# A change to a kernel

A Trainium2 kernel in raw Bass. Each change is traced through the code before it is run; then its result is given, and at the end why.

## The inputs

From the reference program:

~~~python
kernel_name = 'mk_prb_d1_jaxref_r4_5f0852'
~~~

The reference program's inputs, by name, type and shape:

~~~text
L0_attn_x: float32 [4, 512, 1024]
L0_attn_Wq: float32 [1024, 1024]
L0_attn_bq: float32 [1024]
L0_attn_Wk: float32 [1024, 1024]
L0_attn_bk: float32 [1024]
L0_attn_Wv: float32 [1024, 1024]
L0_attn_bv: float32 [1024]
L0_attn_Wo: float32 [1024, 1024]
L0_attn_bo: float32 [1024]
L0_ffn_gate_q: int32 [3584, 1024]
L0_ffn_gate_s: float32 [3584, 8]
L0_ffn_up_q: int32 [3584, 1024]
L0_ffn_up_s: float32 [3584, 8]
L0_ffn_down_q: int32 [1024, 3584]
L0_ffn_down_s: float32 [1024, 28]
~~~

## The kernel

This version passes the check below. Parts that the changes do not touch are left out, as marked.

~~~python
from contextlib import ExitStack
import numpy as np
import concourse.bass as bass
from concourse import mybir
F32 = mybir.dt.float32
F16 = mybir.dt.float16
I32 = mybir.dt.int32
ALU = mybir.AluOpType
ACT = mybir.ActivationFunctionType
AX_X = mybir.AxisListType.X
P = 128
HI, LO = 0, 1
BANK = 512
def build(nc, x_in, Wq, bq, Wk, bk, Wv, bv, Wo, bo, gate_q, gate_s, up_q, up_s, down_q, down_s, out):
    B, S, H = x_in.shape
    T = B * S
    KT = H // P
    DH = 32
    NH = H // DH
    TG = P // DH
    GROUPS = P // TG
    INTER = gate_q.shape[0]
    NI = INTER // P
    TT = T // P
    HALF = T // 2
    CHUNK = T // 4
    CT = CHUNK // P
    EPS = 1e-5
    THRESH = 0.001
    INV_SQRT_D = float(np.float32(1.0 / np.sqrt(DH)))
    W_SCALE = 64.0
    W_UNSCALE = 1.0 / W_SCALE
# ... lines 33 to 35 left out
    ctx_dram = nc.dram_tensor("ctx_scratch", [TT, P, TG, 2, KT, GROUPS], F16).ap()
    xt_dram = nc.dram_tensor("xt_scratch", [TT, P, 2, KT, P], F16).ap()
    with ExitStack() as whole:
        def sem(name):
            return whole.enter_context(nc.semaphore(name))
        def sb(stack, name, shape, dt):
            return stack.enter_context(nc.sbuf_tensor(name, shape, dt))
        ident32 = sb(whole, "ident32", [P, P], F32)
        ident16 = sb(whole, "ident16", [P, P], F16)
        bias_o = sb(whole, "bias_o", [P, KT], F32)
        psum = whole.enter_context(nc.psum_tensor("banks", [P, 8, BANK], F32))
        with ExitStack() as st:
# ... lines 48 to 53 left out
            stats = sb(st, "stats", [P, 2, 6], F32)
            ln_small = sb(st, "ln_small", [P, 8], F32)
            sums = sb(st, "sums", [P, 3, GROUPS], F32)
            with ExitStack() as s1:
                w_rows = sb(s1, "w_rows", [P, 4, H], F32)
# ... lines 59 to 66 left out
        LOWER = 74 * 1024
        lower = sb(whole, "lower", [P, LOWER // 4], F32)
        acc = sb(whole, "acc", [P, 2, KT, HALF], F32)
        xt = sb(whole, "xt", [P, TT, 2, KT, P], F16)
        gate_scale = sb(whole, "gate_scale", [P, NI, KT], F32)
        up_scale = sb(whole, "up_scale", [P, NI, KT], F32)
        down_scale = sb(whole, "down_scale", [P, KT, NI], F32)
        def carve(*wanted):
            at, views = 0, []
            for shape, dt in wanted:
                n = int(np.prod(shape))
                words = n // 2 if dt == F16 else n
                view = lower[:, at:at + words]
# ... lines 80 to 94 left out
        const_mem = sem("const_mem")
        const_ready = sem("const_ready")
        w_loaded = [sem(f"w_loaded{k}") for k in range(4)]
        w_turned = sem("w_turned")
        w_hi = sem("w_hi")
        w_lo = sem("w_lo")
        bias_loaded = sem("bias_loaded")
        bias_turned = sem("bias_turned")
        x_loaded = sem("x_loaded")
        ln_stats = sem("ln_stats")
        ln_mv = sem("ln_mv")
        ln_var = sem("ln_var")
        ln_std = sem("ln_std")
        ln_rstd = sem("ln_rstd")
        xn_ready = sem("xn_ready")
        x_turned = sem("x_turned")
        x_hi = sem("x_hi")
        x_lo = sem("x_lo")
        xt_stored = sem("xt_stored")
        unit_done = sem("unit_done")
        unit_copied = sem("unit_copied")
        unit_hi = sem("unit_hi")
        unit_lo = sem("unit_lo")
        k_turned = sem("k_turned")
        p_turned = [sem(f"p_turned{k}") for k in range(4)]
        batch_done = sem("batch_done")
        batch_out = [sem("batch_out_act"), sem("batch_out_dve")]
        s_done = sem("s_done")
        s_out = sem("s_out")
        row_max = sem("row_max")
        shifted = sem("shifted")
        exp_done = sem("exp_done")
        mask_done = sem("mask_done")
        sum_done = sem("sum_done")
        recip_done = sem("recip_done")
        norm_done = sem("norm_done")
        p_hi = sem("p_hi")
        p_lo = sem("p_lo")
        pv_done = sem("pv_done")
        ctx_hi = sem("ctx_hi")
        ctx_lo = sem("ctx_lo")
        ctx_stored = sem("ctx_stored")
        scales_loaded = sem("scales_loaded")
        xt_loaded = sem("xt_loaded")
        wo_loaded = [sem(f"wo_loaded{k}") for k in range(2)]
        wo_turned = sem("wo_turned")
        wo_hi = sem("wo_hi")
        wo_lo = sem("wo_lo")
        ctx_loaded = [sem(f"ctx_loaded{k}") for k in range(2)]
        proj_done = sem("proj_done")
        proj_out = sem("proj_out")
        q_loaded = [sem(f"q_loaded{k}") for k in range(3)]
        q_conv = [sem(f"q_conv{k}") for k in range(3)]
        q_ready = [sem(f"q_ready{k}") for k in range(3)]
        gu_done = sem("gu_done")
        gu_first = sem("gu_first")
        gu_added = sem("gu_added")
        silu_done = sem("silu_done")
        h_done = sem("h_done")
        h_hi = sem("h_hi")
        h_lo = sem("h_lo")
        down_done = sem("down_done")
        down_copied = sem("down_copied")
        down_added = sem("down_added")
        tail_done = sem("tail_done")
        tail_added = sem("tail_added")
        res_loaded = [sem(f"res_loaded{k}") for k in range(4)]
        y_stored = sem("y_stored")
        anchors = sem("anchors")
        def anchor(eng):
            eng.sem_inc(anchors, 1)
        block = whole.enter_context(nc.Block())
        GATE, UP, DOWN = 0, 1, 2
        Q, K, V = 0, 1, 2
        STEPS = [["S0"], ["S1"], ["S2"], ["S3"], ["X"], ["T4"], ["T5"], [], [], ["T6"], ["T7"], [], ["R0"], ["R1"],
                 ["R2"], ["R3"], ["V0"], ["V1"], [], ["V2"], ["V3"], [], [], []]
        QUARTERS = len(STEPS)
        STATS_AT, ROOT_AT, NORM_AT, SHIFT_AT, EXP_AT, MASK_AT, DIVIDE_AT, P_AT = 0, 2, 2, 3, 5, 7, 7, 8
        LAST_UNITS = (QUARTERS - 2) // 2
        def walk(eng, first, body):
            first()
            body(1)
            with eng.Fori(2, TT - 1) as i:
                body(i)
            body(TT - 1)
            body(TT)
        NEXT_NORM = 18
        def opening(weights, first_x, quarter, next_norm, next_x):
            first_x()
            for w in range(4):
                weights(w)
            for w in range(4, 3 * KT):
                weights(w)
                quarter(w - 4)
                if w == NEXT_NORM:
                    next_norm()
                if w == NEXT_NORM + 2:
                    next_x()
            for s in range(3 * KT - 4, 3 * KT):
                quarter(s)
        def steps_of(i, s):
            for name in STEPS[s]:
                kind, n = name[0], int(name[1:] or 0)
                if kind == "X":
                    if not isinstance(i, int) or i + 1 < TT:
                        yield kind, n
                elif kind == "R":
                    if projects(i):
                        yield kind, n
                else:
                    yield kind, n
        def wo_half(part, n2):
            n, k = n2 // 2, 4 * (n2 % 2)
            return wo_t[:, part, k:k + 4, n * P:(n + 1) * P]
        def wo_bank():
            return psum[:, 1, :].rearrange("p (k r) -> p k r", r=P)
        def output_bank(n):
            return n % 2 if n > KT else 0
        def projects(i):
            return not (isinstance(i, int) and i == TT)
        def wait_pos(eng, s, value):
            if not isinstance(value, int) or value > 0:
                eng.wait_ge(s, value)
        BATCH_BANK = 2
        def pair(n):
            return psum[:, 4 + 2 * n:6 + 2 * n, :].rearrange("p b c -> p (b c)")
        def rows_landed(w):
            return 16 * (w // 4 + 1) + 48 * max(0, w // 4 + 1 - 2 * KT // 4)
        def weight_pair(w):
            n = (4, 6, 2)[w % 3]
            return psum[:, n:n + 2, :].rearrange("p b c -> p (b c)")
        def batch_bank(m):
            return psum[:, BATCH_BANK + m % 2, :].bitcast(F16)
        def s_pair(k):
            return k % 2
        def v_pair(k):
            return (k + 1) % 2
        def block_of(k, r):
            src = pair(v_pair(k)).rearrange("p (g r a b) -> p r b a g", r=TG, a=KT, b=TG)
            return src[r * DH:(r + 1) * DH, r, :, :, :]
        def context_block(k, r, part):
            return ctx_parts[r * DH:(r + 1) * DH, :, part, :, 8 * k:8 * k + 8]
        def unit_view(u):
            return unit32[:, u % 2, :].rearrange("p (h d) -> p h d", d=DH)
        def stack_view(u, part):
            mat, x0 = u // 2, (u % 2) * (NH // 2)
            places = ((0, 1) if part == HI else (2, 3)) if mat == 0 else ((0, 2) if part == HI else (1, 3))
            return [stacks[:, mat, x0:x0 + NH // 2, n * DH:(n + 1) * DH] for n in places]
        k_turns = turned[:, K, :].rearrange("p (x t) -> p x t", t=P)
        def batch_matrix(m):
            return Q if m < 4 else V
        def batch_dest(eng, j, m):
            if batch_matrix(m) == Q:
                wait_pos(eng, s_done, j * 4)
            else:
                wait_pos(eng, pv_done, j * 4)
            return turned[:, batch_matrix(m), :].rearrange("p (t x) -> p t x", x=NH)\
                [:, :, 8 * (m % 4):8 * (m % 4) + 8]
        def batch_source(m):
            return batch_bank(m).rearrange("p (x t) -> p t x", t=P)
        FIRST_DOWN = 16
        EARLY = 16 - FIRST_DOWN // 2
        def downs(t, idx):
            if idx % 2:
                return
            if idx >= FIRST_DOWN and has_prev(t):
                yield 1, (idx - FIRST_DOWN) // 2
            if idx < FIRST_DOWN and not (isinstance(t, int) and t < 2):
                yield 2, EARLY + idx // 2
        def by_dve(d):
            return d % 4 == 0
        def slow_rank(d):
            return d - d // 4 - 1
        SLOTS = []
# ... lines 269 to 272 left out
        GU_SLOT = {unit: n for n, (kind, unit) in enumerate(SLOTS) if kind == "gu"}
        DOWN_SLOT = {unit: n for n, (kind, unit) in enumerate(SLOTS) if kind == "down"}
        def in_use(t, slot):
            kind, unit = SLOTS[slot]
            return kind == "gu" or not isinstance(t, int) or t >= 2 or (t == 1 and unit >= FIRST_DOWN)
        def is_first(slot):
            kind, unit = SLOTS[slot]
            return kind == "gu" and unit // 2 % 8 == 0
        def units_made(t, slot):
            before = (0, 32)[t] if isinstance(t, int) and t < 2 else 36 * t - 6
            return before + sum(in_use(t, n) for n in range(slot + 1))
        def adds_made(t, slot):
            before = (0, 28)[t] if isinstance(t, int) and t < 2 else 32 * t - 6
            return before + sum(in_use(t, n) and not is_first(n) for n in range(slot + 1))
        def has_prev(t):
            return not (isinstance(t, int) and t == 0)
        def has_next(t):
            return not (isinstance(t, int) and t == NI - 1)
        OUT = -1
        LEAD = 11
        TAIL = [(NI - 2, d) for d in range(EARLY, 16)] + [(NI - 1, d) for d in range(LEAD)]
        for d in range(LEAD, 16):
            TAIL += [(OUT, d - LEAD), (NI - 1, d)]
        TAIL += [(OUT, u) for u in range(16 - LEAD, TT)]
        def by_pool(item):
            return item[1] % 3 == 1 if item[0] == OUT else item[1] in (1, 3, 6, 9, 11, 14)
        TAIL_FROM = 12 * (NI - 2) + 6
        TAIL_POOL = [item for item in TAIL if by_pool(item)]
        TAIL_FAST = [item for item in TAIL if not by_pool(item)]
        def made_by(items, half):
            return 1 + max(n for n, (t, d) in enumerate(items) if t == NI - 1 and d // 8 == half)
        CONV_DOWN, CONV_GATE, CONV_UP = 7, 21, 27
        HI_AT0, HI_AT1 = 3, 13
        POOL_AT = {0: ("h", 0), 4: ("l", 0), 10: ("h", 1), 18: ("l", 1)}
        def gu_pair(n):
            return psum[:, 2 * n:2 * n + 2, :].rearrange("p b c -> p (b c)")
        def turned_weights(mat, t):
            if mat == DOWN:
                return down_t[:, :, :, :].rearrange("p a k o -> p (a k o)")[:, bass.ds((t % 2) * KT * P, KT * P)]
            return gu_t[:, mat, :, :].rearrange("p k o -> p (k o)")
        h_flat = h_parts.rearrange("p a b c d -> p (a b c d)")
        def h_part(t, half, part):
            return h_flat[:, bass.ds((t % 2) * (4 * HALF) + (half * 2 + part) * HALF, HALF)]
        def tiles(eng, body):
            body(0)
            body(1)
            with eng.Fori(2, NI - 1) as t:
                body(t)
            body(NI - 1)
        @block.tensor
        def _(pe):
            mm, turn = nc.tensor.matmul, nc.tensor.transpose
            pe.wait_ge(const_ready, 2)
            def weights(w):
                pe.wait_ge(w_loaded[w % 4], rows_landed(w))
                wait_pos(pe, w_hi, w - 2)
                wait_pos(pe, w_lo, w - 2)
                for k in range(KT):
                    last = turn(weight_pair(w)[:, k * P:(k + 1) * P], w_rows[:, w % 4, k * P:(k + 1) * P],
                                ident32[:])
                last.then_inc(w_turned, 1)
            def project(i, s):
# ... lines 335 to 347 left out
            def batch(j, m):
                mat = batch_matrix(m)
                if m % 4 == 0:
                    pe.wait_ge(unit_lo, j * 6 + (2 * mat + 2))
                wait_pos(pe, batch_out[m % 2], j * 4 + m // 2)
                for n in range(8):
                    last = turn(batch_bank(m)[:, n * P:(n + 1) * P], stacks[:, mat, 8 * (m % 4) + n, :], ident16[:])
                last.then_inc(batch_done, 1)
# ... lines 356 to 381 left out
            def first_quarter(s):
                pe.wait_ge(w_hi, 4 * (s // 4) + 4)
                pe.wait_ge(w_lo, 4 * (s // 4) + 4)
                project(0, s)
            def turn_wo(n2):
                n, half = n2 // 2, n2 % 2
                pe.wait_ge(wo_loaded[n % 2], 16 * (n // 2 + 1))
                if n2 == 0:
                    pe.wait_ge(unit_copied, TT * 6)
                else:
                    pe.wait_ge(wo_hi, n2)
                    pe.wait_ge(wo_lo, n2)
                for k in range(4):
                    last = turn(psum[:, 1, k * P:(k + 1) * P],
                                wo_rows[:, n % 2, (4 * half + k) * P:(4 * half + k + 1) * P], ident32[:])
                last.then_inc(wo_turned, 1)
            def output_unit(n, ks):
# ... lines 399 to 432 left out
            def first_tile():
                opening(weights, lambda: None, first_quarter, lambda: None, lambda: None)
                for m in range(4):
                    batch(0, m)
# ... lines 437 to 439 left out
            def pair_free(t, slot):
                tile_of, before = (t, slot - 3) if slot >= 3 else (t - 1, slot + 33)
                if slot < 3 and not has_prev(t):
                    return
                if not in_use(tile_of, before):
                    before -= 3
                if is_first(before):
                    unit = SLOTS[before][1]
                    pe.wait_ge(gu_first, tile_of * 4 + (2 * (unit // 16) + unit % 2 + 1))
                else:
                    pe.wait_ge(gu_added, adds_made(tile_of, before))
            def gate_up(t, idx):
                mat, g, half = idx // 16, idx // 2 % 8, idx % 2
                slot = GU_SLOT[idx]
                if idx in (0, 16):
                    pe.wait_ge(q_ready[mat], 16 * t + 16)
                pair_free(t, slot)
                for c in range(2):
                    for part in (HI, LO):
                        last = mm(psum[:, 2 * (slot % 3) + c, :], gu_t[:, mat, g, :],
                                  xt[:, (2 * half + c) * CT:(2 * half + c + 1) * CT, part, g, :],
                                  start=(part == HI), stop=(part == LO))
                last.then_inc(gu_done, 1)
            def down_fast(t, back, idx, d):
                slot = DOWN_SLOT[idx]
                down_operands(t - back, d)
                pair_free(t, slot)
                down_half(2 * (slot % 3), t - back, d, 0)
                down_half(2 * (slot % 3) + 1, t - back, d, 1).then_inc(gu_done, 1)
            def down_operands(t, d):
                if d == 0:
                    pe.wait_ge(q_ready[DOWN], 16 * t + 16)
                if d % 8 == 0:
                    pe.wait_ge(h_lo, t * 2 + (d // 8 + 1))
            def down_half(bank, t, d, c):
                half, ho = d // 8, d % 8
                weights = down_t[:, :, :, :].rearrange("p a k o -> p (a k o)")
                for part in (HI, LO):
                    at = (t % 2) * (4 * HALF) + ((half * 2 + part) * HALF + c * BANK)
                    last = mm(psum[:, bank, :], weights[:, bass.ds((t % 2) * (KT * P) + ho * P, P)],
                              h_flat[:, bass.ds(at, BANK)], start=(part == HI), stop=(part == LO))
                return last
            def down(t, d, n):
                down_operands(t, d)
                for c in range(2):
                    wait_pos(pe, down_copied, 2 * n + (c - 1))
                    down_half(6 + c, t, d, c).then_inc(down_done, 1)
            pe.wait_ge(proj_out, 4 * KT)
            pe.wait_ge(ctx_lo, TT * 4)
            pe.wait_ge(xt_loaded, 4 * 16)
            def tile(t):
                for idx in range(32):
                    gate_up(t, idx)
                    for back, d in downs(t, idx):
                        if by_dve(d):
                            down_fast(t, back, idx, d)
                        else:
                            down(t - back, d, 12 * (t - back) + slow_rank(d))
            tiles(pe, tile)
            pe.wait_ge(q_ready[DOWN], 16 * NI)
            fast = slow = 0
            def turn_out(u, pair_at, done, halves):
                for k in range(KT):
                    last = turn(psum[:, pair_at + k // 4, (k % 4) * P:(k % 4 + 1) * P],
                                acc[:, u // 8, k, (u % 8) * P:(u % 8 + 1) * P], ident32[:])
                    if k == KT - 1 or (halves and k == KT // 2 - 1):
                        last.then_inc(done, 1)
            for t, d in TAIL:
                pool_n = TAIL_FROM + slow
                if t == OUT and d % 8 == 0:
                    pe.wait_ge(down_added, 2 + TAIL_FROM + made_by(TAIL_POOL, d // 8))
                    pe.wait_ge(tail_added, made_by(TAIL_FAST, d // 8))
                if by_pool((t, d)):
                    if t == OUT:
                        pe.wait_ge(down_copied, 2 * pool_n)
                        turn_out(d, 6, down_done, True)
                    else:
                        down(t, d, pool_n)
                    slow += 1
                else:
                    if fast < 3:
                        pe.wait_ge(gu_added, adds_made(NI - 1, 33 + fast))
                    else:
                        pe.wait_ge(tail_added, fast - 2)
                    if t == OUT:
                        turn_out(d, 2 * (fast % 3), tail_done, False)
                    else:
                        down_operands(t, d)
                        down_half(2 * (fast % 3), t, d, 0)
                        down_half(2 * (fast % 3) + 1, t, d, 1).then_inc(tail_done, 1)
                    fast += 1
        @block.scalar
        def _(act):
            run = nc.scalar.activation
            def weights(w):
                act.wait_ge(w_turned, w + 1)
                run(wt[:, w // KT, HI, :, (w % KT) * P:(w % KT + 1) * P],
                    weight_pair(w).rearrange("p (k r) -> p k r", r=P), ACT.Copy,
                    scale=W_SCALE).then_inc(w_hi, 1)
            def root(i):
                act.wait_ge(ln_var, i + 1)
                run(ln_small[:, 3:4], ln_small[:, 2:3], ACT.Sqrt).then_inc(ln_std, 1)
            def x_part(i):
                act.wait_ge(xn_ready, i + 1)
                wait_pos(act, x_turned, i * 16)
                run(x_parts[:, HI, :], x_tile[:], ACT.Copy).then_inc(x_hi, 1)
            def unit_part(i, u):
                act.wait_ge(unit_copied, i * 6 + (u + 1))
                if u // 2 == K:
                    wait_pos(act, k_turned, i * 16)
                elif not isinstance(i, int) or i:
                    act.wait_ge(batch_done, i * 8 + (2 * (u // 2) - 4))
                dst, src = stack_view(u, HI), unit_view(u)
                for n in range(2):
                    last = run(dst[n], src, ACT.Copy)
                last.then_inc(unit_hi, 1)
            def batch_copy(j, m):
                act.wait_ge(batch_done, j * 8 + (m + 1))
                dst = batch_dest(act, j, m)
                run(dst, batch_source(m), ACT.Copy).then_inc(batch_out[0], 1)
            def scores_out(j, k):
                act.wait_ge(s_done, j * 4 + (k + 1))
                if k == 0:
                    wait_pos(act, mask_done, j)
                src = pair(s_pair(k)).rearrange("p (g h r) -> p g r h", r=TG, h=NH)
                for r in range(TG):
                    last = run(s_c[r * DH:(r + 1) * DH, 8 * k:8 * k + 8, :],
                               src[r * DH:(r + 1) * DH, :, r, :], ACT.Copy, scale=INV_SQRT_D)
                last.then_inc(s_out, 1)
            def exponentials(j):
                act.wait_ge(shifted, j + 1)
                run(p_c[:], p_c[:], ACT.Exp).then_inc(exp_done, 1)
            def prob_hi(j, q):
                if q == 0:
                    act.wait_ge(norm_done, j + 1)
                wait_pos(act, p_turned[q], j * 16)
                for n in range(2):
                    last = run(p_stack[:, 8 * q:8 * q + 8, n, :], p_c[:, 8 * q:8 * q + 8, :], ACT.Copy)
                last.then_inc(p_hi, 1)
            def head_products_hi(j, k):
                act.wait_ge(pv_done, j * 4 + (k + 1))
                if k == 0:
                    wait_pos(act, ctx_stored, j * 64)
                for r in range(TG):
                    last = run(context_block(k, r, HI), block_of(k, r), ACT.Copy)
                last.then_inc(ctx_hi, 1)
            def wo_part(n2):
                act.wait_ge(wo_turned, n2 + 1)
                if n2 == 0:
                    act.wait_ge(unit_done, 6 * TT)
                run(wo_half(HI, n2), wo_bank(), ACT.Copy, scale=W_SCALE).then_inc(wo_hi, 1)
            def output_out(n):
                c, ho = n // KT, n % KT
                act.wait_ge(proj_done, n + 1)
                run(acc[:, c // 2, ho, (c % 2) * CHUNK:(c % 2 + 1) * CHUNK]
                    .rearrange("p (t g r) -> p t g r", g=GROUPS, r=TG),
                    psum[:, output_bank(n), :].rearrange("p (t r g) -> p t g r", r=TG, g=GROUPS), ACT.Identity,
                    bias=bias_o[:, ho:ho + 1], scale=W_UNSCALE).then_inc(proj_out, 1)
            def tile_2(i):
                for s in range(QUARTERS):
                    if not projects(i):
                        if s < 2 * KT:
                            wo_part(s)
                        if s > 2 and s % 2:
                            output_out(s // 2 - 1)
                    for kind, n in steps_of(i, s):
                        if kind == "X":
                            x_part(i + 1)
                        elif kind == "R" and n % 2 == 0:
                            batch_copy(i, n)
                        elif kind == "T" and n % 2 == 0:
                            batch_copy(i - 1, n)
                        elif kind == "S":
                            scores_out(i - 1, n)
                        elif kind == "V":
                            head_products_hi(i - 1, n)
                    if s == ROOT_AT and (not isinstance(i, int) or i + 1 < TT):
                        root(i + 1)
                    if s == EXP_AT:
                        exponentials(i - 1)
                    if s == P_AT:
                        for q in range(4):
                            prob_hi(i - 1, q)
                    if s % 4 == 3 and projects(i):
                        unit_part(i, s // 4)
            root(0)
            def first_quarter(s):
                if s % 4 == 0 and s:
                    unit_part(0, s // 4 - 1)
                if s == QUARTERS - 1:
                    unit_part(0, 5)
            def first_tile():
                opening(weights, lambda: x_part(0), first_quarter, lambda: root(1), lambda: x_part(1))
                batch_copy(0, 0)
                batch_copy(0, 2)
            walk(act, first_tile, tile_2)
            def conv(mat, t):
                act.wait_ge(q_loaded[mat], t * 16 + 16)
                wait_pos(act, q_ready[mat], 16 * t)
                run(q_16[:, mat, :], q_raw[:, mat, :], ACT.Copy).then_inc(q_conv[mat], 1)
            act.wait_ge(xt_stored, 16 * TT)
            act.wait_ge(ctx_lo, TT * 4)
            for n in range(LAST_UNITS, 4 * KT):
                if n == 4 * KT - 4:
                    conv(GATE, 0)
                    conv(UP, 0)
                output_out(n)
            act.wait_ge(scales_loaded, 3 * 16)
            def first_group(t, mat, half):
                acc_of, scale = (g_acc, gate_scale) if mat == GATE else (u_acc, up_scale)
                act.wait_ge(gu_done, units_made(t, GU_SLOT[16 * mat + half]))
                if mat == UP:
                    wait_pos(act, h_done, t * 2 + (half - 1))
                else:
                    wait_pos(act, silu_done, t * 2 + (half - 1))
                anchor(act)
                run(acc_of[:, half, :], gu_pair(GU_SLOT[16 * mat + half] % 3), ACT.Copy,
                    scale=scale[:, :, :].rearrange("p t k -> p (t k)")[:, bass.ds(t * KT, 1)]).then_inc(gu_first, 1)
            def silu(t, half):
                act.wait_ge(gu_added, adds_made(t, GU_SLOT[14 + half]))
                wait_pos(act, h_lo, t * 2 + (half - 1))
                wait_pos(act, h_hi, t * 2 + (half - 1))
                run(h_sb[:, half, :], g_acc[:, half, :], ACT.Silu).then_inc(silu_done, 1)
            def hidden_hi(t, half):
                act.wait_ge(h_done, t * 2 + (half + 1))
                run(h_part(t, half, HI), h_sb[:, half, :], ACT.Copy).then_inc(h_hi, 1)
            def down_copy(t, d, n):
                scale = 1.0
                if not (isinstance(t, int) and t == OUT):
                    scale = down_scale[:, :, :].rearrange("p h t -> p (h t)")[:, bass.ds(t + (d % 8) * NI, 1)]
                act.wait_ge(down_added, n + 1)
                buffer = (n if isinstance(n, int) else slow_rank(d)) % 2
                for c in range(2):
                    act.wait_ge(down_done, 2 * n + (c + 1))
                    anchor(act)
                    run(down_tmp[:, buffer, c * BANK:(c + 1) * BANK], psum[:, 6 + c, :], ACT.Copy, scale=scale)\
                        .then_inc(down_copied, 1)
            def tile(t):
                for idx in range(32):
                    if idx in (0, 1, 16, 17):
                        first_group(t, idx // 16, idx % 2)
                    for back, d in downs(t, idx):
                        if not by_dve(d):
                            down_copy(t - back, d, 12 * (t - back) + slow_rank(d))
                    if idx == CONV_DOWN and has_prev(t):
                        conv(DOWN, t - 1)
                    if idx in (HI_AT0, HI_AT1) and has_prev(t):
                        hidden_hi(t - 1, int(idx == HI_AT1))
                    if idx in (19, 23):
                        silu(t, (idx - 19) // 4)
                    if idx == CONV_GATE and has_next(t):
                        conv(GATE, t + 1)
                    if idx == CONV_UP and has_next(t):
                        conv(UP, t + 1)
            tiles(act, tile)
            conv(DOWN, NI - 1)
# ... lines 696 to 700 left out
        def _(dve):
            v = nc.vector
            def layer_stats(i):
                dve.wait_ge(x_loaded, i * 16 + 16)
                for c in range(2):
                    v.bn_stats(stats[:, c, :], x_tile[:, c * 512:(c + 1) * 512]).then_inc(ln_stats, 1)
                dve.wait_ge(ln_stats, i * 2 + 2)
                anchor(dve)
                v.bn_aggr(ln_small[:, 0:2], stats[:, :, :]).then_inc(ln_mv, 1)
                dve.wait_ge(ln_mv, i + 1)
                v.tensor_scalar(ln_small[:, 2:3], ln_small[:, 1:2], EPS, None, ALU.add).then_inc(ln_var, 1)
            def layer_norm(i):
                dve.wait_ge(ln_std, i + 1)
                v.reciprocal(ln_small[:, 4:5], ln_small[:, 3:4]).then_inc(ln_rstd, 1)
                dve.wait_ge(ln_rstd, i + 1)
                v.tensor_scalar(x_tile[:], x_tile[:], ln_small[:, 0:1], ln_small[:, 4:5],
                                ALU.subtract, ALU.mult).then_inc(xn_ready, 1)
            def x_part(i):
                dve.wait_ge(x_hi, i + 1)
                v.tensor_tensor(x_parts[:, LO, :], x_tile[:], x_parts[:, HI, :], ALU.subtract).then_inc(x_lo, 1)
            def weights(w):
                at = slice((w % KT) * P, (w % KT + 1) * P)
                dve.wait_ge(w_hi, w + 1)
                v.scalar_tensor_tensor(out=wt[:, w // KT, LO, :, at],
                                       in0=weight_pair(w).rearrange("p (k r) -> p k r", r=P), scalar=W_SCALE,
                                       in1=wt[:, w // KT, HI, :, at], op0=ALU.mult,
                                       op1=ALU.subtract).then_inc(w_lo, 1)
            def unit_copy(i, u):
                dve.wait_ge(unit_done, i * 6 + (u + 1))
                wait_pos(dve, unit_lo, i * 6 + (u - 1))
                v.scalar_tensor_tensor(out=unit32[:, u % 2, :], in0=psum[:, u % 2, :], scalar=W_UNSCALE,
                                       in1=bias_qkv[:, u // 2, (u % 2) * BANK:(u % 2 + 1) * BANK],
                                       op0=ALU.mult, op1=ALU.add).then_inc(unit_copied, 1)
            def batch_copy(j, m):
                dve.wait_ge(batch_done, j * 8 + (m + 1))
                dst = batch_dest(dve, j, m)
                v.tensor_copy(dst, batch_source(m)).then_inc(batch_out[1], 1)
            def over_heads(ap):
                return ap.rearrange("p (g a) -> p g a", a=1).broadcast_to((P, GROUPS, DH))
            def softmax_shift(j):
                dve.wait_ge(s_out, j * 4 + 4)
                v.tensor_reduce(sums[:, 0, :], s_c[:], AX_X, ALU.max).then_inc(row_max, 1)
                dve.wait_ge(row_max, j + 1)
                wait_pos(dve, p_lo, j * 4)
                v.tensor_tensor(p_c[:], s_c[:], over_heads(sums[:, 0, :]), ALU.subtract).then_inc(shifted, 1)
            def softmax_mask(j):
                dve.wait_ge(exp_done, j + 1)
                v.scalar_tensor_tensor(out=p_c[:], in0=s_c[:], scalar=THRESH, in1=p_c[:],
                                       op0=ALU.is_gt, op1=ALU.mult).then_inc(mask_done, 1)
                dve.wait_ge(mask_done, j + 1)
                v.tensor_reduce(sums[:, 1, :], p_c[:], AX_X, ALU.add).then_inc(sum_done, 1)
            def softmax_divide(j):
                dve.wait_ge(sum_done, j + 1)
                v.reciprocal(sums[:, 2, :], sums[:, 1, :]).then_inc(recip_done, 1)
                dve.wait_ge(recip_done, j + 1)
                v.tensor_tensor(p_c[:], p_c[:], over_heads(sums[:, 2, :]), ALU.mult).then_inc(norm_done, 1)
            def head_products_lo(j, k):
                dve.wait_ge(ctx_hi, j * 4 + (k + 1))
                for r in range(TG):
                    last = v.tensor_tensor(context_block(k, r, LO), block_of(k, r), context_block(k, r, HI),
                                           ALU.subtract)
                last.then_inc(ctx_lo, 1)
            def wo_part(n2):
                dve.wait_ge(wo_hi, n2 + 1)
                v.scalar_tensor_tensor(out=wo_half(LO, n2), in0=wo_bank(), scalar=W_SCALE, in1=wo_half(HI, n2),
                                       op0=ALU.mult, op1=ALU.subtract).then_inc(wo_lo, 1)
            def tile_2(i):
                more = not isinstance(i, int) or i + 1 < TT
                for s in range(QUARTERS):
                    if s % 4 == 3 and projects(i):
                        unit_copy(i, s // 4)
                    if not projects(i) and s < 2 * KT:
                        wo_part(s)
                    for kind, n in steps_of(i, s):
# ... lines 775 to 780 left out
                        elif kind == "V":
                            head_products_lo(i - 1, n)
                    if s == STATS_AT and more:
                        layer_stats(i + 1)
                    if s == NORM_AT and more:
                        layer_norm(i + 1)
                    if s == SHIFT_AT:
                        softmax_shift(i - 1)
                    if s == MASK_AT:
                        softmax_mask(i - 1)
                    if s == DIVIDE_AT:
                        softmax_divide(i - 1)
            layer_stats(0)
            layer_norm(0)
            def first_quarter(s):
                if s == 4:
                    dve.wait_ge(bias_loaded, 4 * 16)
                    dve.wait_ge(bias_turned, 1)
                if s % 4 == 0 and s:
                    unit_copy(0, s // 4 - 1)
                if s == QUARTERS - 1:
                    unit_copy(0, 5)
            def next_norm():
                layer_stats(1)
                layer_norm(1)
            def first_tile():
                opening(weights, lambda: x_part(0), first_quarter, next_norm, lambda: x_part(1))
                batch_copy(0, 1)
                batch_copy(0, 3)
            walk(dve, first_tile, tile_2)
            dve.wait_ge(scales_loaded, 3 * 16)
            def add_group(t, idx):
                mat, g, half = idx // 16, idx // 2 % 8, idx % 2
                acc_of, scale = (g_acc, gate_scale) if mat == GATE else (u_acc, up_scale)
                slot = GU_SLOT[idx]
                dve.wait_ge(gu_done, units_made(t, slot))
# ... lines 817 to 820 left out
                v.scalar_tensor_tensor(
                    out=acc_of[:, half, :], in0=gu_pair(slot % 3),
                    scalar=scale[:, :, :].rearrange("p t k -> p (t k)")[:, bass.ds(t * KT + g, 1)],
                    in1=acc_of[:, half, :], op0=ALU.mult, op1=ALU.add).then_inc(gu_added, 1)
            def hidden(t, half):
                dve.wait_ge(silu_done, t * 2 + (half + 1))
                dve.wait_ge(gu_added, adds_made(t, GU_SLOT[30 + half]))
                v.tensor_tensor(h_sb[:, half, :], h_sb[:, half, :], u_acc[:, half, :], ALU.mult).then_inc(h_done, 1)
            def hidden_lo(t, half):
                dve.wait_ge(h_hi, t * 2 + (half + 1))
                v.tensor_tensor(h_part(t, half, LO), h_sb[:, half, :], h_part(t, half, HI), ALU.subtract)\
                    .then_inc(h_lo, 1)
            def add_fast(t, back, idx, d):
                slot, half, ho = DOWN_SLOT[idx], d // 8, d % 8
                dve.wait_ge(gu_done, units_made(t, slot))
                if not isinstance(t, int) or t - back > 0:
                    dve.wait_ge(gu_added, adds_made(t - 1, slot))
                v.scalar_tensor_tensor(
                    out=acc[:, half, ho, :], in0=gu_pair(slot % 3),
                    scalar=down_scale[:, :, :].rearrange("p h t -> p (h t)")[:, bass.ds(t + (ho * NI - back), 1)],
                    in1=acc[:, half, ho, :], op0=ALU.mult, op1=ALU.add).then_inc(gu_added, 1)
            def tile(t):
                for idx in range(32):
                    if idx // 2 % 8:
                        add_group(t, idx)
                    for back, d in downs(t, idx):
                        if by_dve(d):
                            add_fast(t, back, idx, d)
# ... lines 849 to 867 left out
        def _(pool):
            g = nc.gpsimd
            g.memset(ident32[:], 0.0).then_inc(const_mem, 1)
            g.memset(ident16[:], 0.0).then_inc(const_mem, 1)
            pool.wait_ge(const_mem, 2)
            for m in (ident32, ident16):
                g.affine_select(out=m[:], in_=m[:], compare_op=ALU.not_equal, fill=1.0, base=0,
                                pattern=[[-1, P]], channel_multiplier=1).then_inc(const_ready, 1)
            pool.wait_ge(bias_loaded, 4 * 16)
            g.tensor_copy(bias_qkv[:, 2, :].rearrange("p (d h) -> p d h", h=NH),
                          unit32[:, :, :].rearrange("p a n -> p (a n)").rearrange("p (h d) -> p d h", d=DH))\
                .then_inc(bias_turned, 1)
            def lo_part(dst, src, hi):
                return g.tensor_tensor(dst, src, hi, ALU.subtract)
            def unit_part(i, u):
                pool.wait_ge(unit_hi, i * 6 + (u + 1))
                src, hi = unit_view(u), stack_view(u, HI)
                for n in range(2):
                    last = lo_part(stack_view(u, LO)[n], src, hi[n])
                last.then_inc(unit_lo, 1)
            def prob_lo(j, q):
                pool.wait_ge(p_hi, j * 4 + (q + 1))
                at = slice(8 * q, 8 * q + 8)
                for n in range(2):
                    last = lo_part(p_stack[:, at, 2 + n, :], p_c[:, at, :], p_stack[:, at, n, :])
                last.then_inc(p_lo, 1)
            def tile_2(i):
                for s in range(QUARTERS):
                    if s == P_AT:
                        for q in range(4):
                            prob_lo(i - 1, q)
                    if s % 4 == 3 and projects(i):
                        unit_part(i, s // 4)
            def first_units():
                for u in range(6):
                    unit_part(0, u)
            walk(pool, first_units, tile_2)
            pool.sem_inc(down_added, 2)
            def add_down(at, half, ho):
                pool.wait_ge(down_copied, at * 2 + 2)
                pool.wait_ge(down_added, at + 1)
                buffer = (at if isinstance(at, int) else slow_rank(8 * half + ho)) % 2
                g.tensor_tensor(acc[:, half, ho, :], acc[:, half, ho, :], down_tmp[:, buffer, :],
                                ALU.add).then_inc(down_added, 1)
            def hidden(t, half):
                pool.wait_ge(silu_done, t * 2 + (half + 1))
                pool.wait_ge(gu_added, adds_made(t, GU_SLOT[30 + half]))
                g.tensor_tensor(h_sb[:, half, :], h_sb[:, half, :], u_acc[:, half, :], ALU.mult).then_inc(h_done, 1)
            def hidden_lo(t, half):
                pool.wait_ge(h_hi, t * 2 + (half + 1))
                g.tensor_tensor(h_part(t, half, LO), h_sb[:, half, :], h_part(t, half, HI), ALU.subtract)\
                    .then_inc(h_lo, 1)
            def tile(t):
                for idx in range(32):
                    for back, d in downs(t, idx):
                        if not by_dve(d):
                            add_down(12 * (t - back) + slow_rank(d), d // 8, d % 8)
                    if idx in POOL_AT and has_prev(t):
                        kind, half = POOL_AT[idx]
                        if kind == "h":
                            hidden(t - 1, half)
                        else:
                            hidden_lo(t - 1, half)
# ... lines 931 to 941 left out
        def _(sp):
            sp.dma_start(x_tile[:], x_rows[0:P, :]).then_inc(x_loaded, 16)
            def load_w(w):
                if w >= 4:
                    sp.wait_ge(w_turned, w - 3)
                if w < 2 * KT:
                    sp.dma_start(w_rows[:, w % 4, :], (Wq, Wk)[w // KT][(w % KT) * P:(w % KT + 1) * P, :])\
                        .then_inc(w_loaded[w % 4], 16)
                else:
                    by_dim = Wv.rearrange("(h d) k -> d h k", d=DH)
                    for n in range(TG):
                        sp.dma_start(w_rows[n * NH:(n + 1) * NH, w % 4, :], by_dim[(w % KT) * TG + n, :, :])\
                            .then_inc(w_loaded[w % 4], 16)
            def load_x(i):
                sp.wait_ge(x_lo, i)
                sp.dma_start(x_tile[:], x_rows[bass.ds(i * P, P), :]).then_inc(x_loaded, 16)
            def xt_slot(i):
                return xt_tile[:, :, :].rearrange("p a b -> p (a b)")[:, bass.ds((i % 2) * (2 * KT * P), 2 * KT * P)]
            def turn_x(i):
                sp.wait_ge(x_lo, i + 1)
                anchor(sp)
                if not isinstance(i, int) or i > 1:
                    sp.wait_ge(xt_stored, i * 16 - 16)
                    anchor(sp)
                    sp.wait_ge(unit_done, i * 6 - 6)
                    anchor(sp)
                sp.dma_start_transpose(xt_slot(i).rearrange("p (n t) -> p n t", t=P),
                                       x_parts[:, :, :].rearrange("p a b -> p (a b)")).then_inc(x_turned, 16)
            def store_xt(i):
                sp.wait_ge(x_turned, i * 16 + 16)
                anchor(sp)
                src = xt_slot(i)
                sp.dma_start(xt_dram.rearrange("t p a k c -> t p (a k c)")[bass.ds(i, 1), :, :]
                             .rearrange("t p c -> (t p) c"), src).then_inc(xt_stored, 16)
            for w in range(4):
                load_w(w)
            turn_x(0)
            for w in range(4, 8):
                load_w(w)
            for dst, b in ((bias_qkv[:, 0, :], bq), (bias_qkv[:, 1, :], bk),
                           (unit32[:, :, :].rearrange("p a n -> p (a n)"), bv)):
                sp.dma_start(dst, b.rearrange("(a n) -> a n", a=1).broadcast_to((P, H))).then_inc(bias_loaded, 16)
            sp.dma_start(bias_o[:], bo.rearrange("(g p) -> p g", p=P),
                         allow_slow_non_contiguous=True).then_inc(bias_loaded, 16)
            load_x(1)
            for w in range(8, 3 * KT):
                load_w(w)
                if w == 12:
                    store_xt(0)
            def store_context(j):
                sp.wait_ge(ctx_lo, j * 4 + 4)
                anchor(sp)
                tile = ctx_dram.rearrange("t p r a k g -> t p (r a k g)")[bass.ds(j, 1), :, :]\
                    .rearrange("t (b d) (r c) -> (t d) b r c", d=DH, r=TG)
                for r in range(TG):
                    sp.dma_start(tile[:, :, r, :], ctx_parts[r * DH:(r + 1) * DH, :, :, :, :]
                                 .rearrange("p b a k g -> p b (a k g)")).then_inc(ctx_stored, 16)
            def turn_k(i):
                if isinstance(i, int) and i == 0:
                    sp.wait_ge(w_turned, 3 * KT)
                sp.wait_ge(unit_lo, i * 6 + (2 * K + 2))
                anchor(sp)
                wait_pos(sp, s_done, i * 4)
                anchor(sp)
                sp.dma_start_transpose(k_turns, stacks[:, K, :, :].rearrange("p x c -> p (x c)"))\
                    .then_inc(k_turned, 16)
            def turn_probs(j, q):
                sp.wait_ge(p_lo, j * 4 + (q + 1))
                if q == 0:
                    anchor(sp)
                    wait_pos(sp, pv_done, j * 4)
                anchor(sp)
                at = slice(8 * q, 8 * q + 8)
                sp.dma_start_transpose(probs_t[:, :].rearrange("p (g c) -> p g c", c=P)[:, at, :],
                                       p_stack[:, at, :, :].rearrange("p g n h -> p (g n h)"))\
                    .then_inc(p_turned[q], 16)
            def load_context(c):
                sp.dma_start(ctx_t[c % 2].rearrange("p (t r) a k g -> p t (r a k g)", r=TG),
                             ctx_dram[c * CT:(c + 1) * CT].rearrange("t p r a k g -> p t (r a k g)"))\
                    .then_inc(ctx_loaded[c % 2], 16)
            def load_wo(n):
                if n >= 2:
                    sp.wait_ge(wo_turned, 2 * (n - 1))
                sp.dma_start(wo_rows[:, n % 2, :], Wo[n * P:(n + 1) * P, :]).then_inc(wo_loaded[n % 2], 16)
            def tile_2(i):
                if not isinstance(i, int) or i + 1 < TT:
                    load_x(i + 1)
                if not isinstance(i, int) or i > 1:
                    store_context(i - 2)
                if not isinstance(i, int) or i + 1 < TT:
                    turn_x(i + 1)
                if not projects(i):
                    for n in range(2, KT):
                        load_wo(n)
                for q in range(4):
                    turn_probs(i - 1, q)
                if not isinstance(i, int) or i + 1 < TT:
                    store_xt(i + 1)
                if projects(i):
                    turn_k(i)
                if not projects(i):
                    sp.wait_ge(unit_done, 6 * TT)
                    load_context(1)
                if isinstance(i, int) and i == TT - 1:
                    sp.wait_ge(unit_done, 6 * (TT - 1) + 2)
                    load_wo(0)
                    load_wo(1)
                    sp.wait_ge(ctx_stored, 64 * 2 * CT)
                    load_context(0)
            def first_tile():
                turn_x(1)
                turn_k(0)
                store_xt(1)
            walk(sp, first_tile, tile_2)
            store_context(TT - 1)
            sp.wait_ge(ctx_stored, 64 * TT)
            sp.wait_ge(xt_stored, 16 * TT)
            sp.wait_ge(pv_done, 4 * TT)
            for dst, s_in in ((gate_scale, gate_s), (up_scale, up_s)):
                sp.dma_start(dst[:], s_in.rearrange("(t p) g -> p t g", p=P)).then_inc(scales_loaded, 16)
            sp.dma_start(down_scale[:], down_s.rearrange("(h p) t -> p h t", p=P)).then_inc(scales_loaded, 16)
            for c in range(4):
                if c < 2:
                    sp.wait_ge(proj_done, KT * (c + 1))
                    load_context(c + 2)
                sp.dma_start(xt[:, c * CT:(c + 1) * CT, :, :, :].rearrange("p t a k c -> p t (a k c)"),
                             xt_dram[c * CT:(c + 1) * CT].rearrange("t p a k c -> p t (a k c)"))\
                    .then_inc(xt_loaded, 16)
            sp.wait_ge(proj_done, 3 * KT)
            def load_q(mat, t):
                wait_pos(sp, q_conv[mat], t)
                anchor(sp)
                if mat == DOWN:
                    sp.dma_start(q_raw[:, DOWN, :].rearrange("p (h i) -> p h i", i=P),
                                 down_q[:, bass.ds(t * P, P)].rearrange("(h p) i -> p h i", p=P))\
                        .then_inc(q_loaded[mat], 16)
                else:
                    src = gate_q if mat == GATE else up_q
                    sp.dma_start(q_raw[:, mat, :], src[bass.ds(t * P, P), :]).then_inc(q_loaded[mat], 16)
            def turn_q(mat, t):
                sp.wait_ge(q_conv[mat], t + 1)
                anchor(sp)
                if mat == GATE and has_prev(t):
                    sp.wait_ge(gu_done, units_made(t - 1, GU_SLOT[15]))
                if mat == UP and has_prev(t):
                    sp.wait_ge(gu_done, units_made(t - 1, GU_SLOT[31]))
                if mat == DOWN and not (isinstance(t, int) and t < 2):
                    sp.wait_ge(down_done, t * 24 - 24)
                    anchor(sp)
                    sp.wait_ge(gu_done, units_made(t, DOWN_SLOT[8]))
                anchor(sp)
                sp.dma_start_transpose(turned_weights(mat, t).rearrange("p (k o) -> p k o", o=P),
                                       q_16[:, mat, :]).then_inc(q_ready[mat], 16)
            for mat in (GATE, UP, DOWN):
                load_q(mat, 0)
            turn_q(GATE, 0)
            turn_q(UP, 0)
            def tile(t):
                load_q(GATE, t + 1)
                load_q(UP, t + 1)
                if has_prev(t):
                    turn_q(DOWN, t - 1)
                    load_q(DOWN, t)
                turn_q(GATE, t + 1)
                turn_q(UP, t + 1)
            tile(0)
            tile(1)
            with sp.Fori(2, NI - 1) as t:
# ... lines 1110 to 1114 left out
            for c in range(4):
                sp.dma_start(x_res[:, 4 * c:4 * c + 4, :],
                             x_rows[4 * c * P:4 * (c + 1) * P, :].rearrange("(t p) h -> p t h", p=P))\
                    .then_inc(res_loaded[c], 16)
            for u in range(TT):
                if by_pool((OUT, u)):
                    sp.wait_ge(down_added, 2 + TAIL_FROM + TAIL_POOL.index((OUT, u)) + 1)
                else:
                    sp.wait_ge(tail_added, TAIL_FAST.index((OUT, u)) + 1)
                sp.dma_start(out_rows[u * P:(u + 1) * P, :], x_res[:, u, :]).then_inc(y_stored, 16)
            sp.wait_ge(y_stored, 16 * TT)
_INS = ["L0_attn_x", "L0_attn_Wq", "L0_attn_bq", "L0_attn_Wk", "L0_attn_bk", "L0_attn_Wv", "L0_attn_bv",
        "L0_attn_Wo", "L0_attn_bo", "L0_ffn_gate_q", "L0_ffn_gate_s", "L0_ffn_up_q", "L0_ffn_up_s",
        "L0_ffn_down_q", "L0_ffn_down_s"]
_OUTS = [((4, 512, 1024), "float32")]
def kernel(**inputs):
# ... lines 1131 to 1136 left out
    for name in _INS:
        a = _np.ascontiguousarray(inputs[name])
        arrays[f"in_{name}_dram"] = a
        args.append(nc.dram_tensor(f"in_{name}_dram", a.shape, _mybir.dt.from_np(a.dtype), kind="ExternalInput").ap())
    for i, (shape, dtype) in enumerate(_OUTS):
        dt = _mybir.dt.from_np(_np.dtype(dtype))
        args.append(nc.dram_tensor(f"out_{i}_dram", shape, dt, kind="ExternalOutput").ap())
# ... lines 1144 to 1148 left out
~~~

## The check

Each version is built for the chip and then run in the instruction-level simulator with its race detector on. The run must end, and the outputs must be finite and agree with the reference within bounds. A version can fail by a data race, a semaphore race, a deadlock, NaN or inf, wrong values, a read of memory that it has not written, or a refusal by the build. The simulator fills memory that was never written with NaN and refuses most reads of bytes that still belong to an earlier tile.

## Change 1, to the kernel above

~~~diff
--- before.py
+++ after.py
@@ -166,10 +166,10 @@
         block = whole.enter_context(nc.Block())
         GATE, UP, DOWN = 0, 1, 2
         Q, K, V = 0, 1, 2
-        STEPS = [["S0"], ["S1"], ["S2"], ["S3"], ["X"], ["T4"], ["T5"], [], [], ["T6"], ["T7"], [], ["R0"], ["R1"],
+        STEPS = [["S0"], ["S1"], ["S2"], ["S3"], [], ["T4"], ["T5"], [], [], ["T6"], ["T7"], ["X"], ["R0"], ["R1"],
                  ["R2"], ["R3"], ["V0"], ["V1"], [], ["V2"], ["V3"], [], [], []]
         QUARTERS = len(STEPS)
-        STATS_AT, ROOT_AT, NORM_AT, SHIFT_AT, EXP_AT, MASK_AT, DIVIDE_AT, P_AT = 0, 2, 2, 3, 5, 7, 7, 8
+        STATS_AT, ROOT_AT, NORM_AT, SHIFT_AT, EXP_AT, MASK_AT, DIVIDE_AT, P_AT = 8, 9, 10, 3, 5, 7, 7, 8
         LAST_UNITS = (QUARTERS - 2) // 2
         def walk(eng, first, body):
             first()
@@ -539,6 +539,7 @@
             def root(i):
                 act.wait_ge(ln_var, i + 1)
                 run(ln_small[:, 3:4], ln_small[:, 2:3], ACT.Sqrt).then_inc(ln_std, 1)
+                run(ln_small[:, 5:6], sums[:, 0, 0:1], ACT.Exp, scale=0.0)
             def x_part(i):
                 act.wait_ge(xn_ready, i + 1)
                 wait_pos(act, x_turned, i * 16)
@@ -1028,14 +1029,13 @@
                     load_x(i + 1)
                 if not isinstance(i, int) or i > 1:
                     store_context(i - 2)
-                if not isinstance(i, int) or i + 1 < TT:
-                    turn_x(i + 1)
                 if not projects(i):
                     for n in range(2, KT):
                         load_wo(n)
                 for q in range(4):
                     turn_probs(i - 1, q)
                 if not isinstance(i, int) or i + 1 < TT:
+                    turn_x(i + 1)
                     store_xt(i + 1)
                 if projects(i):
                     turn_k(i)
~~~

### Trace

1. The hunks.
   - `STEPS`: "X" moves from quarter 4 to quarter 11.
   - The `*_AT` line: stats 0→8, root 2→9, norm 2→10 (x_tile, stats, ln_small; semaphores ln_stats, ln_mv, ln_var, ln_std, ln_rstd, xn_ready, x_hi, x_lo).
   - ACT `root`: a second activation, reading `sums[:, 0, 0:1]` and writing `ln_small[:, 5:6]`, with no increment.
   - SP `tile_2`: `turn_x(i + 1)` moves from before the `load_wo`/`turn_probs` group to after it, just before `store_xt(i + 1)`.

2. Quarter order. Does X still follow norm? On DVE, `layer_stats(i+1)` runs at 8, `layer_norm(i+1)` at 10 and `x_part(i+1)` at 11. On ACT, `root(i+1)` runs at 9 and `x_part(i+1)` at 11. For i=1: stats waits x_loaded>=48, ACT's root waits ln_var>=3, DVE's norm waits ln_std>=3, ACT's X waits xn_ready>=3 and x_turned>=32, and DVE's X waits x_hi>=3. DVE waits for root at quarter 10 and ACT passes root at quarter 9, so these waits form a chain. At i=TT=16 all are guarded off.

3. Can the moved `turn_x` starve something? Its waits move with it: x_lo>=i+2, xt_stored>=16*i and unit_done>=6*i (for i+1>1). SP now first passes `turn_probs(i-1, 0..3)`, which wait for p_lo up to 4*i. Those come from Pool at quarter 8, after ACT's `prob_hi` at the same quarter, which needs norm_done from DVE's divide at quarter 7. None of these needs x_turned of tile i+1. For i=1, x_turned=32 was already supplied by `turn_x(1)` in `first_tile`.

4. After `turn_x(i+1)`, SP does `store_xt(i+1)` and then `turn_k(i)`. Does DVE or ACT need `turn_k(i)` before quarter 11? `turn_k(i)` waits unit_lo>=6i+4, made at quarter 15, so it could not run earlier in any case. Its result feeds scores(i), copied out in tile i+1 through `scores_out(i)`. The head products of i-1 need p_turned, issued earlier. The printed lines show no cycle. The bodies of `project` and `scores` are partly left out.

5. x_tile and x_parts reuse. `load_x(i+1)` still waits x_lo>=i+1, so the last x_tile readers for tile i are done. ACT's overwrite of x_parts waits x_turned>=16*(i+1), meaning the transpose of tile i is complete. All transposes remain on SP's stream, so no second transposing stream appears.

6. The added activation in the steady state. Is its read of `sums[:, 0, 0:1]` ordered with DVE's `tensor_reduce(sums[:, 0, :], ...)`? For i=2, `softmax_shift(1)` writes it at quarter 3. ACT's `exponentials(1)` waits shifted>=2 at quarter 5, before the read at quarter 9. The next write waits s_out>=12, an increment by ACT's `scores_out(2, 3)`, which comes after the read in ACT's queue, and the Trainium skill calls ScalarE's queue strict FIFO. This pair is ordered.

7. The destination: which code uses column 5? ln_small has 8 columns. Printed uses are 0:2, 2:3, 3:4 and 4:5, so column 5 belongs to this write alone. The operands are SBUF [P, 1] fp32, which ScalarE accepts.

8. First trips. Who writes `sums[:, 0, 0:1]` before `root(0)`? ACT calls `root(0)` before `walk`. Its wait, ln_var>=1, comes from DVE's `layer_stats(0)`, which writes only stats and ln_small. `opening` then calls `root(1)` after `weights(18)`. The only printed writer of sums row 0 is `softmax_shift(j)`, called from DVE's `tile_2(i)` as `softmax_shift(i - 1)`, first for i=1 after the opening. The allocation `sb(st, "sums", ...)` sets nothing, and Pool's printed memsets cover only ident32 and ident16. So the reads in `root(0)` and `root(1)` meet bytes never written.

9. Does `scale=0.0` make the read harmless? ScalarE computes `func(scale * in + bias)`: the operand is still fetched, and NaN times 0 is NaN. The Trainium skill gives exp NaN→NaN. Column 5 would hold NaN, although no printed line reads it, so the output is not polluted.

10. Weighing. The moved steps and transpose close on their semaphores. The fault met first is the read in `root(0)`, certain on every schedule. The unwritten read comes before the NaN it produces, so G ranks above E. The forecast is a failure at that read.

Verdict before the run: it reads memory that it has not written, or goes out of bounds (chance of passing: 9 in 100).

### Result

The version read memory that it had not written, or went out of bounds.

~~~text
RuntimeError: Attempt to read data for sbuf tensor sums (id: 17) accessed memory that's uninitialized
~~~

## Trying a fix

Step 8 found this: the message's tensor `sums` is the source of the added Exp, first in `root(0)`. The repair needs an operand already written and waited for; `ln_small[:, 2:3]`, covered by `ln_var`, serves every trip, `root(1)` included, and adds no wait.

~~~diff
--- before.py
+++ after.py
@@ -540,5 +540,5 @@
                 act.wait_ge(ln_var, i + 1)
                 run(ln_small[:, 3:4], ln_small[:, 2:3], ACT.Sqrt).then_inc(ln_std, 1)
-                run(ln_small[:, 5:6], sums[:, 0, 0:1], ACT.Exp, scale=0.0)
+                run(ln_small[:, 5:6], ln_small[:, 2:3], ACT.Exp, scale=0.0)
             def x_part(i):
                 act.wait_ge(xn_ready, i + 1)
~~~

Each `root(i)` now reads column 2 after its `ln_var` wait, so both activations see a written value. The new risk is a later overwrite: the next `layer_stats` follows DVE's `x_part(i)`, whose `x_hi` wait is met by ACT after the Exp. Column 5 stays apart from columns 0 to 4. The moved steps close on their printed waits; left-out `project` lines leave some risk of a hidden second fault. Chance of passing: 87 in 100.

The patched version passed the check.

The run confirms that this operand, written and waited for before each added Exp, passes the simulator and its race detector; the patched version was not run on a chip. In the steady tiles the call of DVE's `x_part` stands in left-out lines, but printed waits give the order that the overwrite argument needs: `load_x(i + 1)` waits for `x_lo >= i + 1`, and `layer_stats(i + 1)` waits for that load. The patch cures the fault by changing the source, not by hiding the read. It adds no wait and gives up no part of the change. `ln_small[:, 1:2]`, which `bn_aggr` writes before the `ln_var` increment, would serve as well.

## Why change 1 failed

The rule, a float32 activation source must be written before it is read, comes from the check. Before the change `root` held only the square root, whose source `ln_small[:, 2:3]` is written by the instruction that raises `ln_var`.

On a chip (not run), the read would return leftover bytes. `ln_small[:, 5:6]` has no printed reader, and `softmax_shift(0)` waits for `s_out >= 4`, which ACT raises after both roots. The outputs would stand, so only the checker objects.

The trace in hindsight. The forecast was right, and by the true cause. Step 8 decided it. The recounts hold: 48, 3 and 32 in step 2, 6i+4 at quarter 15 in step 4, 12 in step 6. Step 9's NaN in column 5 was never reached, since the read was refused first. The patched version keeps the moved quarters and the later `turn_x`, and it passed, which settles steps 2 to 5 for the simulator only. Step 4 rested partly on left-out `project` and `scores` bodies.

To carry over. When an instruction is added to a helper, check its source at the helper's earliest call, including prologue calls, for a completed write that is ordered before the read. A scale of zero does not remove the read of a float32 operand.
